# A change to a kernel

A Trainium2 kernel in Tile. Each change is traced through the code before it is run; then its result is given, and at the end why.

## The inputs

From the reference program:

~~~python
kernel_name = 'mk_hybrid_d1_jaxref_r4_5c9068'
~~~

The reference program's inputs, by name, type and shape:

~~~text
L0_attn_a_x: float32 [4, 1024, 256]
L0_attn_a_ln_gamma: float32 [256]
L0_attn_a_ln_beta: float32 [256]
L0_attn_a_w_qkv: float32 [256, 768]
L0_attn_a_b_qkv: float32 [768]
L0_attn_a_w_out: float32 [256, 256]
L0_attn_a_b_out: float32 [256]
L0_attn_b_Wk: float32 [64, 256]
L0_attn_b_Wv: float32 [64, 256]
L0_attn_b_Wq: float32 [64, 256]
L0_attn_b_Wo: float32 [256, 64]
L0_attn_b_ckw: float32 [64, 4]
L0_attn_b_ckb: float32 [64]
L0_attn_b_cvw: float32 [64, 4]
L0_attn_b_cvb: float32 [64]
L0_attn_b_cqw: float32 [64, 4]
L0_attn_b_cqb: float32 [64]
L0_attn_b_mW1: float32 [64, 64]
L0_attn_b_mW2: float32 [64, 64]
L0_attn_b_aW: float32 [64, 256]
L0_attn_b_ab: float32 [64]
L0_attn_b_eW: float32 [64, 256]
L0_attn_b_eb: float32 [64]
L0_attn_b_tW: float32 [64, 256]
L0_attn_b_tb: float32 [64]
L0_attn_b_norm_g: float32 [256]
L0_attn_b_gW: float32 [256, 256]
L0_attn_b_gb: float32 [256]
L0_ffn_weight: float32 [256, 256]
~~~

## The kernel

This version passes the check below. Parts that the changes do not touch are left out, as marked.

~~~python
from collections import deque
from contextlib import ExitStack
import concourse.bass as bass
import concourse.tile as tile
from concourse import mybir
from concourse.masks import make_identity
from concourse._compat import with_exitstack
F32 = mybir.dt.float32
AF = mybir.ActivationFunctionType
ALU = mybir.AluOpType
AX = mybir.AxisListType
PSUM = bass.MemoryType.PSUM
DRAM = bass.MemoryType.DRAM
P = 128
B, S, C = 4, 1024, 256
NT = S // P
H, HD = 16, 16
SL = 32
NG = H // 4
KR = HD + 1
VW = 8 * KR + SL - KR
D = 64
# ... lines 23 to 34 stand in the diff
    drp = ctx.enter_context(tc.tile_pool(name="drp", bufs=2, space=DRAM))
    ident = keep.tile([P, P], F32, name="ident")
    make_identity(nc, ident)
    nhalf = keep.tile([P, 8], F32, name="nhalf")
    G.memset(nhalf, -0.5)
    X = keep.tile([P, B, NT, C], F32, name="X")
    ffn = keep.tile([P, 2, C], F32, name="ffn")
    wo = keep.tile([P, 2, C], F32, name="wo")
    dq = [drk.tile([C, S], F32, name=f"dq{b}") for b in range(B)]
    dk = [drk.tile([C, S], F32, name=f"dk{b}") for b in range(B)]
    dv = [drk.tile([2, P, NT, VW], F32, name=f"dv{b}") for b in range(B)]
    dh = [drk.tile([P, 2, B, P], F32, name=f"dh{c}") for c in range(NT)]
    dzer = drk.tile([NG, N5], F32, name="dzer")
# ... lines 48 to 51 left out
        G.tensor_tensor(out=r[:, :n], in0=t[:, :n], in1=nhalf[:, :n], op=ALU.pow)
# ... lines 53 to 64 left out
    def norm_apply(dst, src, rn, n):
        r, nb = rn
        for i in range(n):
            A.activation(dst[i], src[i], AF.Identity, scale=r[:, i : i + 1], bias=nb[:, i : i + 1])
    def ffn_add(ps, hT):
        for cc in range(2):
            T.matmul(ps, lhsT=hT[:, cc, :], rhs=ffn[:, cc, :], start=cc == 0, stop=cc == 1)
# ... lines 72 to 75 left out
    cst = ctx.enter_context(tc.tile_pool(name="cst2", bufs=1))
    wvk = cst.tile([P, 2, P], F32, name="wvk")
    wqq = cst.tile([P, 2, P], F32, name="wqq")
    wae = cst.tile([P, 2, P], F32, name="wae")
    wt = cst.tile([P, 2, D], F32, name="wt")
    woT = cst.tile([D, C], F32, name="woT")
    gwT = cst.tile([P, 2, C], F32, name="gwT")
    gb_bc = cst.tile([P, C], F32, name="gb_bc")
    cw_vk = cst.tile([P, 5], F32, name="cw_vk")
    cw_qq = cst.tile([P, 5], F32, name="cw_qq")
    b_ae = cst.tile([P, 1], F32, name="b_ae")
    b_t = cst.tile([P, 1], F32, name="b_t")
    off = cst.tile([P, 2], F32, name="off")
    ident4 = cst.tile([P, 4, P], F32, name="ident4")
    oa = cst.tile([D, P], F32, name="oa")
    oe = cst.tile([P, P], F32, name="oe")
# ... lines 92 to 99 stand in the diff
    stp = ctx.enter_context(tc.tile_pool(name="stp", bufs=2))
    xsp = ctx.enter_context(tc.tile_pool(name="xsp", bufs=1))
    def new_state(c):
        s1 = stp.tile([P, B, 2, D], F32, tag="s1", name=f"s1_{c}")
        s2 = stp.tile([P, B, D], F32, tag="s2", name=f"s2_{c}")
        w2 = stp.tile([D, B, D], F32, tag="w2", name=f"w2_{c}")
        return s1, s2, w2
    state = new_state(0)
    slp = ctx.enter_context(tc.tile_pool(name="slp", bufs=1))
# ... lines 109 to 115 stand in the diff
        return pools["m"].tile(shape, F32, tag="m", name=name)
    kslots = [slp.tile([P, S], F32, name=f"kslot{i}") for i in range(5)]
    qslots = [slp.tile([P, N5], F32, name=f"qslot{i}") for i in range(3)]
    ngs = [slp.tile([P, SL], F32, name=f"ng{i}") for i in range(2)]
    def extra(t):
        return t.rearrange("(i r) n -> i r n", r=SL)[:, HD, :]
    units = [
        (k, b, tuple(range(g, g + N5 // w)))
        for k, (t0, w) in enumerate(BLOCKS)
        for b in range(B)
        for g in range(0, NG, N5 // w)
    ]
    U = len(units)
    vals, kS, qS, aS = {}, {}, {}, {}
    k_slot = {}
    for u, (k, b, gs) in enumerate(units):
        for e in range(len(gs)):
            k_slot[u, e] = len(k_slot) % len(kslots)
    def load_keys(u, groups):
        if u >= U:
            return
        k, b, gs = units[u]
        for e in groups:
            if e >= len(gs) or (u, e) in kS:
                continue
            kt = kS[u, e] = kslots[k_slot[u, e]]
            for i in range(4):
                h = 4 * gs[e] + i
                nc.sync.dma_start(kt[SL * i : SL * i + HD, :], dk[b][HD * h : HD * h + HD, :])
    def load_queries(u):
        if u >= U or u in qS:
            return
        k, b, gs = units[u]
        t0, w = BLOCKS[k]
        q = qS[u] = qslots[u % 3]
        nc.sync.dma_start(extra(q), dzer)
        for e, g in enumerate(gs):
            for i in range(4):
                h = 4 * g + i
                nc.sync.dma_start(
                    q[SL * i : SL * i + HD, e * w : (e + 1) * w], dq[b][HD * h : HD * h + HD, t0 : t0 + w]
                )
    def load_values(u):
        k, b, gs = units[u]
# ... lines 160 to 163 left out
    def maxima(u, n, pr):
        k, b, gs = units[u]
# ... lines 166 to 169 left out
        ps = pools["s"].tile([P, 2, N5], F32, tag="s", name=f"mx_{u}_{n}_{pr}")
        for e in range(2):
            o = SL * (2 * pr + e)
            T.matmul(
                ps[:, e, :], lhsT=qS[u][o : o + SL, j * P : (j + 1) * P],
                rhs=kt[o : o + SL, hf * N5 : (hf + 1) * N5], start=True, stop=True,
            )
        V.tensor_reduce(nms[u][:, hf, 2 * pr : 2 * pr + 2, j], ps, AX.X, ALU.max, negate=True)
    def maxima_rows(u):
# ... lines 179 to 187 left out
        for i in range(4):
            nc.sync.dma_start(
                qS[u][SL * i + HD : SL * i + KR, :].rearrange("o (j k r) -> o j k r", k=4, r=SL),
                d[:, 4 * i : 4 * i + 4, :].rearrange("k j r -> j k r").unsqueeze(0),
            )
    pts = {}
    def scores(u, kc, pr):
        k, b, gs = units[u]
        w = BLOCKS[k][1]
        ps = pools["s"].tile([P, 2, N5], F32, tag="s", name=f"sc_{u}_{kc}_{pr}")
        for g in range(len(gs)):
            for e in range(2):
                o = SL * (2 * pr + e)
# ... lines 201 to 204 left out
        pt = pts[u, kc, pr] = ptp.tile([P, 2, N5], F32, tag="pt", name=f"pt_{u}_{kc}_{pr}")
        A.activation(pt, ps, AF.Exp, scale=1.0 / HD**0.5)
    avs = {}
    def weigh(u, kc, parts):
        k, b, gs = units[u]
        if kc == 0 and parts[0] == 0:
            avs[u] = avp.tile([P, N5], F32, tag="av", name=f"av_{u}")
        v = vals[k, b, gs[0] // 2]
        w = N5 // 2
# ... lines 214 to 222 left out
        if kc == NT - 1 and parts[-1] == 1:
            a = pools["a"].tile([P, N5], F32, tag="a", name=f"a_{u}")
            V.tensor_copy(a, avs[u])
            for e, g in enumerate(gs):
                wb = BLOCKS[k][1]
                aS[k, b, g] = a[:, e * wb : (e + 1) * wb]
    xs_of = {}
    def finish(b, t):
        k = max(i for i, (t0, w) in enumerate(BLOCKS) if t0 <= t * P)
        o = t * P - BLOCKS[k][0]
        n = f"{b}_{t}"
        tp = mps([P, H, SL], f"tp_{n}")
        for g in range(NG):
            T.transpose(
                tp[:, 4 * g : 4 * g + 4, :].rearrange("p h s -> p (h s)"), aS[k, b, g][:, o : o + P], ident
# ... lines 238 to 283 stand in the diff
        tps = mps([P, P], f"tps_{n}")
# ... lines 285 to 309 stand in the diff
                    o = (2 * c + b) * P
                    T.matmul(ps[:, c, :, b], lhsT=w[:, o : o + P], rhs=ot, start=True, stop=True)
            c0 = BLOCKS[k][0] // P + h
# ... lines 313 to 319 stand in the diff
        return t
    hids = {}
    def chunk(c, box):
        wk, lp = pools["wk"], pools["lp"]
        full = [P, B, P]
        def work(name):
            return wk.tile(full, F32, tag="w", name=f"{name}_{c}")
        def own(name, shape=full, tag=None):
            return lp.tile(shape, F32, tag=tag or name, name=f"{name}_{c}")
        hidT = hids[c]
        def projected(w, name):
            ps = mps(full, f"{name}_{c}")
# ... lines 332 to 335 left out
        for what, w, cw in (("vk", wvk, cw_vk), ("qq", wqq, cw_qq)):
            ps = projected(w, f"{what}ps")
            r = wk.tile([P, B, P + 3], F32, tag="w", name=f"r{what}_{c}")
# ... lines 339 to 341 left out
                G.tensor_copy(r[:, :, 0:3], carry[what])
            A.copy(r[:, :, 3:], ps)
            carry[what] = small.tile([P, B, 3], F32, tag=f"cy{what}", name=f"cy{what}_{c}", bufs=2)
            G.tensor_copy(carry[what], r[:, :, P : P + 3])
            y = got[what] = own(what)
            A.activation(y, r[:, :, 0:P], AF.Identity, scale=cw[:, 0:1], bias=cw[:, 4:5])
            for j in range(1, 4):
# ... lines 349 to 360 stand in the diff
        nat = own("nat")
        A.copy(nat, ps)
        sq = wk.tile([P, B, D], F32, tag="w", name=f"sqk_{c}")
# ... lines 364 to 370 stand in the diff
        A.activation(oma, pa, AF.Identity, bias=off[:, 0:1])
        pe = mps(full, f"pe_{c}")
        T.matmul(flat(pe), lhsT=oe[D:, :], rhs=flat(sg)[D:, :], start=True, stop=True)
        eta = own("eta", tag="m2")
        A.activation(eta, pe, AF.Identity, bias=off[:, 1:2])
        V.tensor_copy(fe[:, :, 0:1], eta[:, :, 0:1])
        V.tensor_copy(x1[D:, :, 0:1], oma[D:, :, 0:1])
# ... lines 378 to 383 left out
            )
        scan(x1, eta, fe, slice(0, D))
        au1 = own("au1")
        scan(au1, oma, x1)
        au2 = own("au2")
        nc.sync.dma_start(au2[:D], au1[D:])
        nc.sync.dma_start(au2[D:], au1[:D])
# ... lines 391 to 400 stand in the diff
        for b in range(B):
            T.matmul(ps[:, b, :], lhsT=vk[D:, b, :], rhs=qq[D:, b, :], start=True, stop=True)
        kqm = own("kqm")
        V.tensor_mul(kqm, ps, ms)
        G.tensor_mul(qq, qq, au1)
        last = c + 1 == NT
        if not last:
            lT = small.tile([P, B], F32, tag="lT", name=f"lT_{c}")
            G.tensor_copy(lT, ls[:, :, P - 1])
            mT = small.tile([P, B], F32, tag="mT", name=f"mT_{c}")
            G.tensor_copy(mT, ms[:, :, P - 1])
            kl = own("kl")
# ... lines 413 to 432 stand in the diff
            T.matmul(zT[:, b, :], lhsT=s1[D:, b, 0, :], rhs=vk[D:, b, :], start=True, stop=True)
        aT = own("aT", [D, B, P])
        A.activation(aT, zT, AF.Tanh, scale=0.5)
        V.scalar_tensor_tensor(out=aT, in0=aT, scalar=1.0, in1=zT, op0=ALU.add, op1=ALU.mult)
        zn = mps([P, B, D], f"zn_{c}")
        for b in range(B):
            T.matmul(zn[:, b, :], lhsT=vk[D:, b, :], rhs=s1[D:, b, 0, :], start=True, stop=True)
        dra = own("dra", [P, 3, B, D])
        sn = own("sn", [P, B, D])
        A.activation(sn, zn, AF.Tanh, scale=0.5)
        V.scalar_tensor_tensor(out=dra[:, 2], in0=sn, scalar=1.0, in1=zn, op0=ALU.add, op1=ALU.mult)
# ... lines 444 to 451 stand in the diff
        rT = own("rT", [D, B, P], tag="sq")
        V.scalar_tensor_tensor(out=rT, in0=prT, scalar=0.5, in1=vk[:D], op0=ALU.mult, op1=ALU.subtract)
        prn = mps([P, B, D], f"prn_{c}")
        for b in range(B):
            T.matmul(prn[:, b, :], lhsT=aT[:, b, :], rhs=s2[:D, b, :], start=True, stop=True)
# ... lines 457 to 463 stand in the diff
        V.scalar_tensor_tensor(out=dra[:, 0], in0=t1, scalar=1.0, in1=da, op0=ALU.add, op1=ALU.mult)
        sq = own("sq", [P, 3, B, D])
        A.activation(sq, dra, AF.Square)
        ss = small.tile([P, 3, B], F32, tag="ss", name=f"ss_{c}")
        V.tensor_reduce(ss, sq, AX.X, ALU.add)
        n2 = small.tile([P, B], F32, tag="n2", name=f"n2_{c}")
        V.tensor_mul(n2, ss[:, 0, :], kk)
# ... lines 471 to 473 left out
        G.tensor_tensor(out=n2, in0=n2, in1=nhalf[:, :B], op=ALU.pow)
        wt_ = small.tile([P, B], F32, tag="wt", name=f"wt_{c}")
        V.scalar_tensor_tensor(out=wt_, in0=n2, scalar=1.0, in1=thn[:, c, :], op0=ALU.min, op1=ALU.mult)
        dzw = own("dzw", [P, B, 2, D])
        wb = wt_.unsqueeze(2).to_broadcast([P, B, D])
        V.tensor_mul(dzw[:, :, 0, :], dra[:, 0], wb)
        G.tensor_copy(dzw[:, :, 1, :], dzw[:, :, 0, :])
        rw = own("rw", [P, B, D])
        V.tensor_mul(rw, dra[:, 1], wb)
        if not last:
# ... lines 484 to 492 stand in the diff
            for b in range(B):
                T.matmul(p2[:, b, :], lhsT=d2[:, b, :], rhs=s2[:, b, :], start=True, stop=False)
                T.matmul(p2[:, b, :], lhsT=al[:, b, :], rhs=rw[:, b, :], start=False, stop=True)
            A.copy(after[1], p2)
            p1 = mps([P, B, D], f"p1_{c}")
            for b in range(B):
                T.matmul(p1[:, b, :], lhsT=d1[:, b, :], rhs=s1[:, b, 0, :], start=True, stop=False)
# ... lines 500 to 506 stand in the diff
            T.matmul(
                hp_[:, b, :], lhsT=dzw[:, b].rearrange("p e o -> p (e o)"), rhs=kqm[:, b, :], start=False, stop=True
            )
        h = own("h", tag="m1")
        A.activation(h, hp_, AF.Tanh, scale=0.5)
        V.scalar_tensor_tensor(out=h, in0=h, scalar=1.0, in1=hp_, op0=ALU.add, op1=ALU.mult)
        hau = own("hau", tag="m2")
        G.tensor_mul(hau, h, au2)
        if not last:
            pw = mps([D, B, D], f"pw_{c}")
            for b in range(B):
# ... lines 518 to 538 stand in the diff
        o2 = op.tile([P, B, C], F32, tag="o2", name=f"o2_{c}")
        gt = op.tile([P, B, C], F32, tag="gt", name=f"gt_{c}")
        ss = small.tile([P, B], F32, tag="oss", name=f"oss_{c}")
        for b in range(B):
            ps = mps([P, 2, C], f"ops_{c}_{b}")
            T.matmul(ps[:, 0, :], lhsT=ret[:, b, :], rhs=woT, start=True, stop=True)
            for cc in range(2):
                T.matmul(ps[:, 1, :], lhsT=hidT[:, cc, b, :], rhs=gwT[:, cc, :], start=cc == 0, stop=cc == 1)
# ... lines 547 to 553 stand in the diff
                out=gt[:, b, :], in0=o2[:, b, :], scalar=r[:, b : b + 1], in1=gt[:, b, :], op0=ALU.mult, op1=ALU.mult
# ... lines 555 to 579 stand in the diff
            for cc in range(2):
                ps = mps([P, P], f"{name}{cc}")
                T.transpose(ps[:, :rows], src[:rows, cc * P : (cc + 1) * P], ident[:rows, :rows])
                V.tensor_copy(dst[:, cc, :], ps[:, :rows])
        with nc.allow_non_contiguous_dma(reason="small constants"):
            for t, w_, b_, r in (
                (cw_vk, cvw, cvb, slice(0, D)), (cw_vk, ckw, ckb, slice(D, P)),
                (cw_qq, cqw, cqb, slice(0, D)), (cw_qq, cqw, cqb, slice(D, P)),
            ):
                nc.sync.dma_start(t[r, 0:4], w_)
# ... lines 590 to 594 left out
            ng_bc = sp.tile([P, C], F32, name="ng_bc")
            nc.sync.dma_start(ng_bc, row(norm_g))
            nc.sync.dma_start(gb_bc, row(gb))
        G.tensor_mul(gb_bc, gb_bc, ng_bc)
        G.tensor_scalar(b_ae, b_ae, 0.5, None, ALU.mult)
        for n, (dst, lo, hi) in enumerate(((wvk, Wv, Wk), (wqq, Wq, Wq), (wae, aW, eW))):
            t = sp.tile([P, C], F32, tag="nat", name=f"nat{n}")
# ... lines 602 to 612 stand in the diff
        nc.sync.dma_start(gn, gW.rearrange("(oc p) i -> p oc i", p=P))
        for oc in range(2):
            o = slice(oc * P, (oc + 1) * P)
            ps = mps([P, P], f"wops{oc}")
            T.transpose(ps[:D, :], wn[:, oc, :], ident)
            V.tensor_copy(woT[:, o], ps[:D, :])
            for ic in range(2):
# ... lines 620 to 626 stand in the diff
        G.memset(oe, 0.45 / D)
        G.memset(ot, 0.0)
        G.memset(ot[:D, 0:1], 1.0 / D)
        G.memset(ot[D:, 1:2], 1.0 / D)
        G.memset(off[:, 0:1], 0.95)
# ... lines 632 to 646 stand in the diff
        G.memset(m2, 0.0)
        nc.sync.dma_start(m1[:, D:], mW1)
        nc.sync.dma_start(m2[:, :D], mW2)
        s1, s2, w2 = state
        ps1 = mps([P, D], "m1ps")
        T.transpose(ps1, m1, ident[:D, :D])
# ... lines 653 to 665 stand in the diff
            wg = cst1.tile([P, 2, 3 * C], F32, name="wg")
            bqk = cst1.tile([P, 4], F32, name="bqk")
            bo = cst1.tile([P, C], F32, name="bo")
            lnp = s1_.enter_context(tc.tile_pool(name="lnp", bufs=2))
            hTp = s1_.enter_context(tc.tile_pool(name="hTp", bufs=1))
            cmp_ = s1_.enter_context(tc.tile_pool(name="cmp", bufs=4))
            vtp = s1_.enter_context(tc.tile_pool(name="vtp", bufs=1))
            xts = {}
            def load_x(b, hf):
                t = lnp.tile([P, 4, C], F32, tag="x", name=f"x_{b}_{hf}")
                nc.sync.dma_start(t, x[b, hf * N5 : (hf + 1) * N5, :].rearrange("(n p) c -> p n c", p=P))
# ... lines 677 to 680 left out
            zer = lnp.tile([NG, N5], F32, tag="h", name="zer")
# ... lines 682 to 691 left out
            with tc.tile_pool(name="set", bufs=1) as sp, tc.tile_pool(name="setp", bufs=2, space=PSUM) as spp:
                raw = sp.tile([P, 2, 3 * C], F32, name="raw")
                A.dma_start(raw, w_qkv.rearrange("(cc p) n -> p cc n", p=P))
                fw = sp.tile([P, 2, C], F32, name="fw")
# ... lines 696 to 699 left out
                bor = sp.tile([P, C], F32, name="bor")
                with nc.allow_non_contiguous_dma(reason="small constants"):
                    nc.sync.dma_start(gam, ln_gamma.rearrange("(cc p) -> p cc", p=P))
                    nc.sync.dma_start(bet, ln_beta.rearrange("(cc p) -> p cc", p=P))
                    nc.sync.dma_start(bqr, b_qkv[: 2 * C].rearrange("(n p) -> p n", p=P))
                    nc.sync.dma_start(bvT, b_qkv[2 * C :].rearrange("(n p) -> p n", p=P))
                    A.dma_start(bor, row(b_out))
                A.dma_start(wo, w_out.rearrange("(cc p) n -> p cc n", p=P))
                A.dma_start(fw, ffn_w.rearrange("(oc p) i -> p oc i", p=P))
# ... lines 709 to 720 left out
                G.tensor_copy(bvb, bvT.unsqueeze(2).to_broadcast([P, 2, P]))
                ps = spp.tile([P, C], F32, tag="fps", name="bops")
# ... lines 723 to 729 left out
                tot = spp.tile([P, 1], F32, tag="tot", name="tot", bufs=1)
                T.matmul(tot, lhsT=ones, rhs=asum, start=True, stop=True)
                sc = sp.tile([P, 3], F32, name="sc")
                V.tensor_scalar(sc[:, 0:1], tot, 1.0 / (C * C), 1e-5, ALU.mult, ALU.max)
                V.tensor_scalar(sc[:, 1:2], sc[:, 0:1], 0.5, None, ALU.mult)
                V.tensor_scalar(sc[:, 2:3], sc[:, 0:1], -0.5, None, ALU.mult)
                pos = sp.tile([P, 2, C], F32, name="pos")
# ... lines 737 to 739 left out
                for ic in range(2):
                    ps = spp.tile([P, C], F32, tag="fps", name=f"fps{ic}")
                    for oc in range(2):
                        T.transpose(ps[:, oc * P : (oc + 1) * P], pos[:, oc, ic * P : (ic + 1) * P], ident)
# ... lines 744 to 749 left out
            def project(b):
                hT = hTp.tile([P, 2, S], F32, tag="hT", name=f"hT_{b}")
                for hf in range(2):
                    if (b, hf) not in xts:
                        load_x(b, hf)
                    xt = xts[b, hf]
                    h = lnp.tile([P, 4, C], F32, tag="h", name=f"h_{b}_{hf}")
                    st = small.tile([P, 4, 6], F32, tag="ln_st", name=f"st_a{b}{hf}")
                    mv = small.tile([P, 4, 2], F32, tag="ln_mv", name=f"mv_a{b}{hf}")
                    r = small.tile([P, 6, 4], F32, tag="rr", name=f"rr_a{b}{hf}")
                    for i in range(4):
# ... lines 761 to 767 stand in the diff
                    G.tensor_mul(r[:, 2, :], r[:, 2, :], mv[:, :, 1])
                    G.tensor_scalar(r[:, 2, :], r[:, 2, :], EPS_LN, None, ALU.add)
# ... lines 770 to 788 stand in the diff
                    G.tensor_add(Xh, Xh, h)
                for n in (0, 2, 1, 3):
                    dst = (dq if n < 2 else dk)[b][(n % 2) * P : (n % 2) * P + P, :]
                    for hf in range(2):
                        o = slice(hf * N5, (hf + 1) * N5)
                        ps = mps([P, N5], f"cps_{b}_{n}_{hf}")
                        for cc in range(2):
                            T.matmul(
                                ps, lhsT=wg[:, cc, n * P : (n + 1) * P], rhs=hT[:, cc, o], start=cc == 0, stop=cc == 1
                            )
# ... lines 799 to 805 stand in the diff
                    ps = mps([P, 2, C], f"vps_{b}_{i}")
                    for e in range(2):
                        o = (i + e) * P
                        for cc in range(2):
                            T.matmul(
                                ps[:, e, :], lhsT=hT[:, cc, o : o + P], rhs=wg[:, cc, 2 * C :],
                                start=cc == 0, stop=cc == 1,
                            )
                    for e in range(2):
# ... lines 815 to 856 stand in the diff
                pend = None
                if todo:
                    mu, n = todo[0]
                    maxima(mu, n, 1 - pr)
                    if pr == 1:
                        todo.popleft()
                        if n == NT - 1:
                            pend = mu
                if u is not None:
                    scores(u, kc, pr)
                if pend is not None:
                    maxima_rows(pend)
            late = None
            def unit(u, halves):
                nonlocal late
                for kc in range(NT):
                    if kc == 0:
# ... lines 874 to 881 stand in the diff
                            load_values(u + 1)
                    for pr in range(2):
                        half(u, kc, pr)
                        if late is not None:
                            if halves:
                                weigh(*late, (pr,))
                            elif pr == 1:
                                weigh(*late, (0, 1))
                            if pr == 1 and late[1] == NT - 1:
                                ended(late[0])
                        yield pr
                    late = (u, kc)
                    if kc == NT - 2:
                        room_for(u)
            box = {"state": state}
# ... lines 897 to 915 stand in the diff
                pools["m"] = ph.enter_context(tc.tile_pool(name="mps", bufs=1, space=PSUM))
                sp2 = ph.enter_context(tc.tile_pool(name="set2", bufs=1))
                for u in range(2):
                    load_queries(u)
                    load_keys(u, (0,))
                load_values(0)
# ... lines 922 to 970 stand in the diff
_INS = [f'L0_attn_a_{n}' for n in _A] + [f'L0_attn_b_{n}' for n in _B] + ['L0_ffn_weight']
_OUTS = [((B, S, C), 'float32')]
def kernel(**inputs):
    import numpy as _np
    import concourse.bacc as _bacc
    import concourse.tile as _tile
    from concourse import mybir as _mybir
    from concourse.bass_utils import run_bass_kernel_spmd as _run
    nc = _bacc.Bacc("TRN2", target_bir_lowering=False, num_devices=1)
    arrays, args = {}, []
    for name in _INS:
        a = _np.ascontiguousarray(inputs[name])
        arrays[f"in_{name}_dram"] = a
        args.append(nc.dram_tensor(f"in_{name}_dram", a.shape, _mybir.dt.from_np(a.dtype), kind="ExternalInput").ap())
    for i, (shape, dtype) in enumerate(_OUTS):
        dt = _mybir.dt.from_np(_np.dtype(dtype))
        args.append(nc.dram_tensor(f"out_{i}_dram", shape, dt, kind="ExternalOutput").ap())
    with _tile.TileContext(nc) as tc:
        tile_hybrid(tc, *args)
# ... lines 990 to 992 left out
~~~

## The check

Each version is built for the chip and then run in the instruction-level simulator with its race detector on. The run must end, and the outputs must be finite and agree with the reference within bounds. A version can fail by a data race, a semaphore race, a deadlock, NaN or inf, wrong values, a read of memory that it has not written, or a refusal by the build. The simulator fills memory that was never written with NaN and refuses most reads of bytes that still belong to an earlier tile. Tile gives a tile its slot at its first write; tiles of one tag take their slots in the order in which the code first writes them, while other ready work may be reordered; a deadlock over slots is found when the kernel is built.

## Change 1, to the kernel above

~~~diff
--- before.py
+++ after.py
@@ -23,12 +23,22 @@
 N5 = 512
 EPS_LN = 1e-5
 BLOCKS = ((0, 512), (512, 256), (768, 256))
+class Counted:
+    def __init__(self, engine):
+        self.engine, self.columns = engine, 0
+    def matmul(self, out, **kw):
+        self.columns += max(2 * out.free_size(), 240)
+        self.engine.matmul(out, **kw)
+    def transpose(self, out, *args):
+        self.columns += max(2 * out.free_size(), 240)
+        self.engine.transpose(out, *args)
 @with_exitstack
 def tile_hybrid(ctx: ExitStack, tc: tile.TileContext, x, ln_gamma, ln_beta, w_qkv, b_qkv, w_out, b_out,
                 Wk, Wv, Wq, Wo, ckw, ckb, cvw, cvb, cqw, cqb, mW1, mW2, aW, ab, eW, eb, tW, tb,
                 norm_g, gW, gb, ffn_w, out):
     nc = tc.nc
-    V, G, A, T = nc.vector, nc.gpsimd, nc.scalar, nc.tensor
+    V, G, A = nc.vector, nc.gpsimd, nc.scalar
+    T = Counted(nc.tensor)
     keep = ctx.enter_context(tc.tile_pool(name="keep", bufs=1))
     small = ctx.enter_context(tc.tile_pool(name="small", bufs=4))
     drk = ctx.enter_context(tc.tile_pool(name="drk", bufs=1, space=DRAM))
@@ -92,8 +102,6 @@
     ot = cst.tile([P, 2], F32, name="ot")
     j1 = cst.tile([P, P], F32, name="j1")
     j2 = cst.tile([P, P], F32, name="j2")
-    k1 = cst.tile([P, P], F32, name="k1")
-    k2 = cst.tile([P, P], F32, name="k2")
     thn = cst.tile([P, NT, B], F32, name="thn")
     fe = cst.tile([P, B, P], F32, name="fe")
     x1 = cst.tile([P, B, P], F32, name="x1")
@@ -109,7 +117,7 @@
     vp = ctx.enter_context(tc.tile_pool(name="vp", bufs=2))
     ngp = ctx.enter_context(tc.tile_pool(name="ngp", bufs=2))
     ptp = ctx.enter_context(tc.tile_pool(name="ptp", bufs=4))
-    epp = ctx.enter_context(tc.tile_pool(name="epp", bufs=2))
+    epp = ctx.enter_context(tc.tile_pool(name="epp", bufs=1))
     avp = ctx.enter_context(tc.tile_pool(name="avp", bufs=1, space=PSUM))
     pools = {"a": ctx.enter_context(tc.tile_pool(name="asp", bufs=8))}
     def mps(shape, name):
@@ -238,46 +246,44 @@
             )
         rd = small.tile([P, H], F32, tag="rd", name=f"rd_{n}")
         V.reciprocal(rd, tp[:, :, 0])
-        at = epp.tile([P, H, HD], F32, tag="at", name=f"at_{n}")
+        at = epp.tile([P, H, HD], F32, tag=f"at{t % 2}", name=f"at_{n}")
         V.tensor_tensor(out=at, in0=tp[:, :, 1:KR], in1=rd.unsqueeze(2).to_broadcast([P, H, HD]), op=ALU.mult)
-        yield
+        yield 1
         tq = mps([P, 2, P], f"tq_{n}")
         for cc in range(2):
             T.transpose(tq[:, cc, :], at[:, 8 * cc : 8 * cc + 8, :].rearrange("p h d -> p (h d)"), ident)
-        aT = epp.tile([P, 2, P], F32, tag="tT", name=f"aT_{n}")
+        aT = epp.tile([P, 2, P], F32, tag=f"tT{t % 2}", name=f"aT_{n}")
         A.copy(aT, tq)
-        yield
+        yield 1
         po = mps([P, C], f"po_{n}")
         for cc in range(2):
             T.matmul(po, lhsT=aT[:, cc, :], rhs=wo[:, cc, :], start=cc == 0, stop=cc == 1)
         Xi = X[:, b, t, :]
         V.tensor_add(Xi, Xi, po)
         r = norm_stats([Xi], 1, f"c{n}")
-        hn = epp.tile([P, C], F32, tag="hn", name=f"hn_{n}")
+        hn = epp.tile([P, C], F32, tag=f"hn{t % 2}", name=f"hn_{n}")
         norm_apply([hn], [Xi], r, 1)
-        yield
-        yield
+        yield 2
         th = mps([P, 2, P], f"th_{n}")
         for cc in range(2):
             T.transpose(th[:, cc, :], hn[:, cc * P : (cc + 1) * P], ident)
-        hnT = epp.tile([P, 2, P], F32, tag="tT", name=f"hnT_{n}")
+        hnT = epp.tile([P, 2, P], F32, tag=f"tT{t % 2}", name=f"hnT_{n}")
         A.copy(hnT, th)
-        yield
+        yield 1
         pf = mps([P, C], f"pf_{n}")
         ffn_add(pf, hnT)
         V.tensor_add(Xi, Xi, pf)
         r = norm_stats([Xi], 1, f"d{n}")
-        hd = epp.tile([P, C], F32, tag="hn", name=f"hd_{n}")
+        hd = epp.tile([P, C], F32, tag=f"hn{t % 2}", name=f"hd_{n}")
         norm_apply([hd], [Xi], r, 1)
-        yield
-        yield
+        yield 2
         tg = mps([P, 2, P], f"tg_{n}")
         for cc in range(2):
             T.transpose(tg[:, cc, :], hd[:, cc * P : (cc + 1) * P], ident)
-        hdT = epp.tile([P, 2, P], F32, tag="tT", name=f"hdT_{n}")
+        hdT = epp.tile([P, 2, P], F32, tag=f"tT{t % 2}", name=f"hdT_{n}")
         A.copy(hdT, tg)
         nc.sync.dma_start(dh[t][:, :, b, :], hdT)
-        yield
+        yield 1
         if k not in xs_of:
             xs_of[k] = xsp.tile([P, BLOCKS[k][1] // P, 2, P], F32, tag="xs", name=f"xs_{k}")
         hf = slice(D * (b // 2), D * (b // 2) + D)
@@ -285,25 +291,24 @@
         for cc in range(2):
             T.matmul(tps[hf, :], lhsT=wt[:, cc, :], rhs=hdT[:, cc, :], start=cc == 0, stop=cc == 1)
         A.activation(xs_of[k][hf, o // P, b % 2, :], tps[hf, :], AF.Identity, bias=b_t[hf])
-        yield
+        yield 1
     carry = {}
     def theta(k):
         xs = xs_of.pop(k)
         n = BLOCKS[k][1] // P
         for h in range(0, n, 2):
             xh = xs[:, h : h + 2].rearrange("p c b t -> p (c b t)")
-            u = pools["th"].tile([P, N5], F32, tag="u", name=f"u_{k}_{h}")
+            u = pools["wk"].tile([P, N5], F32, tag="w", name=f"u_{k}_{h}")
             V.scalar_tensor_tensor(out=u, in0=xh, scalar=-1.0, in1=xh, op0=ALU.mult, op1=ALU.min)
             A.activation(u, u, AF.Exp)
-            w = pools["th"].tile([P, N5], F32, tag="w", name=f"w_{k}_{h}")
+            w = pools["wk"].tile([P, N5], F32, tag="w", name=f"w_{k}_{h}")
             V.tensor_scalar(w, u, 1.0, None, ALU.add)
-            yield
+            yield 1
             V.scalar_tensor_tensor(out=u, in0=w, scalar=-1.0, in1=u, op0=ALU.add, op1=ALU.subtract)
             A.activation(w, w, AF.Ln)
             G.tensor_sub(w, w, u)
             V.scalar_tensor_tensor(out=w, in0=xh, scalar=0.0, in1=w, op0=ALU.max, op1=ALU.add)
-            yield
-            yield
+            yield 2
             ps = mps([P, 2, 2, 2], f"thp_{k}_{h}")
             for c in range(2):
                 for b in range(2):
@@ -313,7 +318,7 @@
             V.tensor_scalar(
                 thn[:, c0 : c0 + 2, :], ps.rearrange("p c h b -> p c (h b)"), -0.01, None, ALU.mult
             )
-            yield
+            yield 1
     def load_hid(c):
         t = pools["hid"].tile([P, 2, B, P], F32, tag="hid", name=f"hid_{c}")
         nc.sync.dma_start(t, dh[c])
@@ -349,12 +354,12 @@
                 V.scalar_tensor_tensor(
                     out=y, in0=r[:, :, j : j + P], scalar=cw[:, j : j + 1], in1=y, op0=ALU.mult, op1=ALU.add
                 )
-            yield
+            yield 1
         vk, qq = got["vk"], got["qq"]
         ps = projected(wae, "aeps")
         sg = work("sg")
         A.activation(sg, ps, AF.Tanh, bias=b_ae, scale=0.5)
-        yield
+        yield 1
         ps = mps(full, f"natp_{c}")
         for b in range(B):
             T.transpose(ps[:, b, :], vk[:, b, :], ident)
@@ -364,7 +369,7 @@
         G.tensor_mul(sq, nat[:, :, D:], nat[:, :, D:])
         kk = small.tile([P, B], F32, tag="kk", name=f"kk_{c}")
         V.tensor_reduce(kk, sq, AX.X, ALU.add)
-        yield
+        yield 1
         pa = mps(full, f"pa_{c}")
         T.matmul(flat(pa), lhsT=oa, rhs=flat(sg)[:D, :], start=True, stop=True)
         oma = own("oma", tag="m1")
@@ -391,10 +396,10 @@
         el = small.tile([P, B], F32, tag="el", name=f"el_{c}")
         with nc.allow_non_contiguous_dma(reason="a column"):
             nc.sync.dma_start(el[D:, :], x1[:D, :, P - 1])
-        yield
+        yield 1
         ls = work("ls")
         scan(ls, eta, ident4)
-        yield
+        yield 1
         ms = own("ms")
         scan(ms, oma, ls)
         ps = mps(full, f"kqp_{c}")
@@ -413,20 +418,16 @@
             for t, o in ((lT, 0), (mT, D)):
                 G.tensor_mul(kl[:, :, o : o + D], nat[:, :, D:], t.unsqueeze(2).to_broadcast([P, B, D]))
             ds = []
-            for name, j, au, k, xe in (
-                ("d1", j1, au1, k1, x1[:, :, P - 1 : P]), ("d2", j2, au2, k2, el.unsqueeze(2))
-            ):
+            for name, j, au, xe in (("d1", j1, au1, x1[:, :, P - 1 : P]), ("d2", j2, au2, el.unsqueeze(2))):
                 d = own(name)
                 t = work(f"{name}t")
                 h = slice(0, D) if name == "d1" else slice(D, P)
                 G.tensor_mul(d, j.unsqueeze(1).to_broadcast(full), au[:, :, P - 1 : P].to_broadcast(full))
-                G.tensor_mul(
-                    t[h], k.unsqueeze(1).to_broadcast(full)[h], xe[h].to_broadcast([D, B, P])
-                )
+                G.tensor_mul(t[h], ident.unsqueeze(1).to_broadcast(full)[h], xe[h].to_broadcast([D, B, P]))
                 G.tensor_add(d[h], d[h], t[h])
                 ds.append(d)
             d1, d2 = ds
-        yield
+        yield 1
         s1, s2, w2 = box["state"]
         zT = mps([D, B, P], f"zT_{c}")
         for b in range(B):
@@ -444,8 +445,7 @@
         t1 = own("t1", [P, B, D])
         V.scalar_tensor_tensor(out=t1, in0=sn, scalar=-1.0, in1=dra[:, 2], op0=ALU.add, op1=ALU.mult)
         V.scalar_tensor_tensor(out=t1, in0=t1, scalar=-0.5, in1=sn, op0=ALU.mult, op1=ALU.add)
-        yield
-        yield
+        yield 2
         prT = mps([D, B, P], f"prT_{c}")
         for b in range(B):
             T.matmul(prT[:, b, :], lhsT=s2[:D, b, :], rhs=aT[:, b, :], start=True, stop=True)
@@ -457,7 +457,7 @@
         V.scalar_tensor_tensor(
             out=dra[:, 1], in0=prn, scalar=0.5, in1=nat[:, :, :D], op0=ALU.mult, op1=ALU.subtract
         )
-        yield
+        yield 1
         da = mps([P, B, D], f"da_{c}")
         for b in range(B):
             T.matmul(da[:, b, :], lhsT=rT[:, b, :], rhs=w2[:, b, :], start=True, stop=True)
@@ -484,9 +484,7 @@
             al = work("al")
             for t, o in ((mT, 0), (lT, D)):
                 G.tensor_mul(al[:, :, o : o + D], dra[:, 2], t.unsqueeze(2).to_broadcast([P, B, D]))
-        yield
-        yield
-        yield
+        yield 3
         if not last:
             after = new_state(c + 1)
             p2 = mps([P, B, D], f"p2_{c}")
@@ -500,7 +498,7 @@
                 T.matmul(p1[:, b, :], lhsT=kl[:, b, :], rhs=dzw[:, b, 0, :], start=False, stop=True)
             V.tensor_copy(after[0][:, :, 0, :], p1)
             A.copy(after[0][:, :, 1, :], p1)
-            yield
+            yield 1
         hp_ = mps(full, f"hp_{c}")
         for b in range(B):
             T.matmul(hp_[:, b, :], lhsT=s1[:, b].rearrange("p e o -> p (e o)"), rhs=qq[:, b, :], start=True, stop=False)
@@ -518,21 +516,20 @@
                 T.transpose(pw[:, b, :], after[1][:D, b, :], ident[:D, :D])
             A.copy(after[2], pw)
             box["state"] = after
-        yield
-        yield
+        yield 2
         ah = mps(full, f"ah_{c}")
         for b in range(B):
             T.matmul(ah[:, b, :], lhsT=aT[:, b, :], rhs=h[:D, b, :], start=True, stop=True)
         ahm = work("ahm")
         V.tensor_mul(ahm, ah, ms)
-        yield
+        yield 1
         rp = mps([D, B, P], f"rp_{c}")
         for b in range(B):
             T.matmul(rp[:, b, :], lhsT=s2[:, b, :], rhs=hau[:, b, :], start=True, stop=False)
             T.matmul(rp[:, b, :], lhsT=rw[:, b, :], rhs=ahm[:, b, :], start=False, stop=True)
         ret = box["ret", c] = pools["op"].tile([D, B, P], F32, tag="ret", name=f"ret_{c}")
         A.activation(ret, rp, AF.Copy, scale=0.5)
-        yield
+        yield 1
     def output(c, box):
         op = pools["op"]
         ret, hidT = box.pop(("ret", c)), hids.pop(c)
@@ -547,7 +544,7 @@
             A.copy(o2[:, b, :], ps[:, 0, :])
             V.tensor_add(gt[:, b, :], ps[:, 1, :], gb_bc)
             A.activation(ps[:, 0, :], o2[:, b, :], AF.Square, accum_out=ss[:, b : b + 1])
-            yield
+            yield 1
         r = rsqrt(ss, B, 1.0 / C, 1e-6, f"o{c}")
         for b in range(B):
             V.scalar_tensor_tensor(
@@ -555,25 +552,22 @@
             )
         Xc = X[:, :, c, :]
         G.tensor_add(Xc, Xc, gt)
-        yield
-        yield
+        yield 2
         xb = [X[:, b, c, :] for b in range(B)]
         rn = norm_stats(xb, B, f"e{c}")
         norm_apply([o2[:, b, :] for b in range(B)], xb, rn, B)
-        yield
-        yield
-        yield
+        yield 3
         for b in range(B):
             ps = mps([P, 2, P], f"oth_{c}_{b}")
             for cc in range(2):
                 T.transpose(ps[:, cc, :], o2[:, b, cc * P : (cc + 1) * P], ident)
-            hT = epp.tile([P, 2, P], F32, tag="tT", name=f"ohT_{c}_{b}")
+            hT = op.tile([P, 2, P], F32, tag="hT", name=f"ohT_{c}_{b}", bufs=2)
             A.copy(hT, ps)
-            yield
+            yield 1
             pf = mps([P, C], f"opf_{c}_{b}")
             ffn_add(pf, hT)
             V.tensor_add(gt[:, b, :], X[:, b, c, :], pf)
-            yield
+            yield 1
         nc.sync.dma_start(out[:, c * P : (c + 1) * P, :].rearrange("b p c -> p b c"), gt)
     def memory_setup(sp):
         def transposed(dst, src, rows, name):
@@ -602,11 +596,11 @@
             nc.sync.dma_start(t[:D, :], lo)
             nc.sync.dma_start(t[D:, :], hi)
             transposed(dst, t, P, f"wps{n}")
-            yield
+            yield 1
         tn = sp.tile([D, C], F32, tag="nat", name="tn")
         nc.sync.dma_start(tn, tW)
         transposed(wt, tn, D, "wpst")
-        yield
+        yield 1
         wn = sp.tile([P, 2, D], F32, name="wn")
         nc.sync.dma_start(wn, Wo.rearrange("(oc p) i -> p oc i", p=P))
         gn = sp.tile([P, 2, C], F32, name="gn")
@@ -620,7 +614,7 @@
                 ps = mps([P, P], f"gwps{oc}{ic}")
                 T.transpose(ps, gn[:, oc, ic * P : (ic + 1) * P], ident)
                 V.tensor_tensor(out=gwT[:, ic, o], in0=ps, in1=ng_bc[:, o], op=ALU.mult)
-            yield
+            yield 1
         for i in range(4):
             G.tensor_copy(ident4[:, i, :], ident)
         G.memset(oa, -0.05 / D)
@@ -632,15 +626,13 @@
         G.memset(off[:, 1:2], 0.5)
         G.memset(fe, 0.0)
         G.memset(x1, 0.0)
-        for t in (j1, j2, k1, k2):
+        for t in (j1, j2):
             G.memset(t, 0.0)
         V.tensor_copy(j1[:D, D:], ident[:D, :D])
         V.tensor_copy(j1[D:, D:], ident[D:, D:])
         V.tensor_copy(j2[:D, :D], ident[:D, :D])
         V.tensor_copy(j2[D:, :D], ident[D:, D:])
-        V.tensor_copy(k1[:D, :D], ident[:D, :D])
-        V.tensor_copy(k2[D:, D:], ident[D:, D:])
-        yield
+        yield 1
         m1 = sp.tile([D, P], F32, name="m1")
         m2 = sp.tile([D, P], F32, name="m2")
         G.memset(m1, 0.0)
@@ -653,13 +645,13 @@
         for b in range(B):
             for e in range(2):
                 V.tensor_copy(s1[:, b, e, :], ps1)
-        yield
+        yield 1
         ps2 = mps([P, D], "m2ps")
         T.transpose(ps2, m2, ident[:D, :D])
         for b in range(B):
             V.tensor_copy(s2[:, b, :], ps2)
             G.tensor_copy(w2[:, b, :], m2[:, :D])
-        yield
+        yield 1
     with tc.manual_schedule(engines={mybir.EngineType.PE}):
         with ExitStack() as s1_:
             cst1 = s1_.enter_context(tc.tile_pool(name="cst1", bufs=1))
@@ -761,7 +753,7 @@
                         V.bn_stats(st[:, i, :], xt[:, i, :])
                         V.bn_aggr(mv[:, i, :], st[:, i, :])
                         if i % 2:
-                            yield
+                            yield 1
                     V.tensor_scalar(r[:, 0, :], mv[:, :, 1], EPS_LN, None, ALU.add)
                     G.tensor_tensor(out=r[:, 1, :], in0=r[:, 0, :], in1=nhalf[:, :4], op=ALU.pow)
                     G.tensor_mul(r[:, 2, :], r[:, 1, :], r[:, 1, :])
@@ -770,19 +762,19 @@
                     G.tensor_tensor(out=r[:, 3, :], in0=r[:, 2, :], in1=nhalf[:, :4], op=ALU.pow)
                     G.tensor_mul(r[:, 4, :], r[:, 1, :], r[:, 3, :])
                     G.tensor_mul(r[:, 5, :], r[:, 2, :], r[:, 3, :])
-                    yield
+                    yield 1
                     for i in range(4):
                         V.tensor_scalar(
                             h[:, i, :], xt[:, i, :], mv[:, i, 0:1], r[:, 4, i : i + 1], ALU.subtract, ALU.mult
                         )
                         if i % 2:
-                            yield
+                            yield 1
                     for cc in range(2):
                         ps = mps([P, N5], f"hps_{b}_{hf}_{cc}")
                         for i in range(4):
                             T.transpose(ps[:, i * P : (i + 1) * P], h[:, i, cc * P : (cc + 1) * P], ident)
                         A.copy(hT[:, cc, hf * N5 : (hf + 1) * N5], ps)
-                        yield
+                        yield 1
                     Xh = X[:, b, 4 * hf : 4 * hf + 4, :]
                     G.tensor_add(Xh, xt, bo.unsqueeze(1).to_broadcast([P, 4, C]))
                     G.tensor_mul(h, h, r[:, 5, :].unsqueeze(2).to_broadcast([P, 4, C]))
@@ -799,7 +791,7 @@
                         c = cmp_.tile([P, N5], F32, tag="c", name=f"c_{b}_{n}_{hf}")
                         A.activation(c, ps, AF.Identity, bias=bqk[:, n : n + 1])
                         nc.sync.dma_start(dst[:, o], c)
-                        yield
+                        yield 1
                 v = vtile
                 vh = v[:, :, :, : 8 * KR].rearrange("p g t (h d) -> p g t h d", d=KR)
                 for i in range(0, NT, 2):
@@ -815,42 +807,51 @@
                         V.tensor_copy(
                             vh[:, :, i + e, :, 1:], ps[:, e, :].rearrange("p (g h d) -> p g h d", g=2, d=HD)
                         )
-                    yield
+                    yield 1
                 for g in range(2):
                     nc.sync.dma_start(dv[b][g], v[:, g])
             with tc.tile_pool(name="mp0", bufs=6, space=PSUM) as mp0:
                 pools["m"] = mp0
                 for _ in project(0):
                     pass
-            queue = deque()
-            soon, outs = deque(), deque()
-            left = {}
-            batch_no = {}
-            def run(gens):
-                while gens:
-                    if next(gens[0], 0) is None:
-                        return True
-                    gens.popleft()
-                return False
-            def run_finish(first=0):
-                while len(queue) > first:
-                    n, k, g = queue[first]
-                    if next(g, 0) is None:
-                        return True
-                    del queue[first]
-                    left[k] -= 1
-                return False
+            lanes = {"memory": [], "outputs": [], "before": [], "even": [], "odd": []}
+            at = {"half": 0, "due": 0.0}
+            left = [B * (w // P) for t0, w in BLOCKS]
+            def start(lane, gen, key=None):
+                lanes[lane].append([gen, at["half"], key])
+            def piece(lane):
+                w = lanes[lane][0]
+                gap = next(w[0], None)
+                if gap is None:
+                    lanes[lane].pop(0)
+                else:
+                    w[1] = at["half"] + gap
+            def beside(columns, most=99):
+                at["half"] += 1
+                at["due"] = min(at["due"] + columns, 2.5 * columns)
+                for lane in lanes:
+                    while lanes[lane] and lanes[lane][0][1] <= at["half"] and most > 0:
+                        if at["due"] <= 0 and lane != "memory":
+                            break
+                        c = T.columns
+                        piece(lane)
+                        at["due"] -= T.columns - c
+                        most -= T.columns > c
+            def through(lane, first=lambda key: True):
+                while lanes[lane] and first(lanes[lane][0][2]):
+                    piece(lane)
             def ended(u):
                 k, b, gs = units[u]
+                def tile_of(t):
+                    yield from finish(b, t)
+                    left[k] -= 1
                 if gs[-1] == NG - 1:
                     t0, w = BLOCKS[k]
                     for t in range(t0 // P, (t0 + w) // P):
-                        queue.append((u, k, finish(b, t)))
+                        start(("even", "odd")[t % 2], tile_of(t), u)
             def room_for(u):
-                while queue and queue[0][0] < u - 7:
-                    run_finish()
-            for k, (t0, w) in enumerate(BLOCKS):
-                left[k] = B * (w // P)
+                for lane in ("even", "odd"):
+                    through(lane, lambda key: key < u - 7)
             todo = deque((u, n) for u in range(U) for n in range(NT))
             LEAD = 3
             def half(u, kc, pr):
@@ -874,8 +875,7 @@
                         load_keys(u + 1, range(1, 4))
                     if kc == 1:
                         if u + 2 < U and units[u + 2][0] == 0 and units[u + 2][1] != units[u + 1][1]:
-                            while run(soon):
-                                pass
+                            through("before")
                         load_queries(u + 2)
                         load_keys(u + 2, (0,))
                         if u + 1 < U:
@@ -897,19 +897,16 @@
             def memory():
                 for k, (t0, w) in enumerate(BLOCKS):
                     while left[k]:
-                        yield False
+                        yield 1
                     c0, c1 = t0 // P, (t0 + w) // P
                     hids[c0] = load_hid(c0)
-                    for _ in theta(k):
-                        yield True
+                    yield from theta(k)
                     for c in range(c0, c1):
-                        while run(outs):
-                            pass
+                        through("outputs")
                         if c + 1 < c1:
                             hids[c + 1] = load_hid(c + 1)
-                        for _ in chunk(c, box):
-                            yield True
-                        outs.append(output(c, box))
+                        yield from chunk(c, box)
+                        start("outputs", output(c, box))
             n0 = sum(1 for k, _, _ in units if k == 0)
             with ExitStack() as ph:
                 pools["s"] = ph.enter_context(tc.tile_pool(name="sps", bufs=3, space=PSUM))
@@ -922,49 +919,33 @@
                 for _ in range(NT + LEAD):
                     half(None, None, 0)
                     half(None, None, 1)
-                others = deque([memory_setup(sp2)])
                 for u in range(n0):
                     if units[u][2][0] == 0 and units[u][1] + 1 < B:
-                        soon.append(project(units[u][1] + 1))
+                        start("before", project(units[u][1] + 1))
+                        if u == 0:
+                            start("before", memory_setup(sp2))
                     for pr in unit(u, True):
-                        run(soon) or run(others) or run_finish()
-                while run(others):
-                    pass
+                        beside(700, 1)
+                through("before")
         with ExitStack() as ph:
             pools["wk"] = ph.enter_context(tc.tile_pool(name="wk", bufs=3))
             pools["lp"] = ph.enter_context(tc.tile_pool(name="lp", bufs=1))
             pools["op"] = ph.enter_context(tc.tile_pool(name="op", bufs=1))
-            pools["th"] = ph.enter_context(tc.tile_pool(name="th", bufs=1))
             pools["hid"] = ph.enter_context(tc.tile_pool(name="hidp", bufs=2))
-            mem = memory()
+            start("memory", memory())
             with tc.tile_pool(name="sps2", bufs=2, space=PSUM) as sps, tc.tile_pool(
                 name="mps2", bufs=3, space=PSUM
             ) as mp2:
                 pools["s"], pools["m"] = sps, mp2
-                busy = False
                 for u in range(n0, U):
-                    for pr in unit(u, False):
-                        if pr == 0 or not busy:
-                            busy = next(mem, False)
-                        if pr == 0 and run(outs):
-                            continue
-                        run_finish()
-                        if not busy:
-                            run_finish(1)
+                    for pr in unit(u, True):
+                        beside(1200)
                 weigh(*late, (0, 1))
                 ended(late[0])
             with tc.tile_pool(name="mps3", bufs=7, space=PSUM) as mp3:
                 pools["m"] = mp3
-                while left[len(BLOCKS) - 1]:
-                    run_finish()
-                    run_finish(1)
-                    run(outs)
-                    next(mem, None)
-                more = True
-                while more or outs:
-                    if more:
-                        more = next(mem, None) is not None
-                    run(outs)
+                while any(lanes.values()):
+                    beside(2000)
 _A = ['x', 'ln_gamma', 'ln_beta', 'w_qkv', 'b_qkv', 'w_out', 'b_out']
 _B = ['Wk', 'Wv', 'Wq', 'Wo', 'ckw', 'ckb', 'cvw', 'cvb', 'cqw', 'cqb', 'mW1', 'mW2', 'aW', 'ab', 'eW', 'eb', 'tW', 'tb',
       'norm_g', 'gW', 'gb']
~~~

### Trace

1. The hunks, in the diff's order.
 - `Counted` wraps `nc.tensor` and sums `max(2 * out.free_size(), 240)` per matmul or transpose.
 - `k1`, `k2` are dropped; `t[h]` is built from `ident`.
 - `epp` goes from 2 buffers to 1, with tags `at`, `tT`, `hn` split by `t % 2`.
 - Every bare `yield` now carries a gap in halves.
 - `theta` takes `u`, `w` from `wk` tag `w` (3 buffers); pool `th` goes.
 - `output` takes `hT` from `op`, `bufs=2`.
 - Queues become lanes: memory, outputs, before, even, odd, driven by `beside` with a column budget `due`.
 - The phase loops call `beside(700, 1)`, `beside(1200)`, `beside(2000)`.

2. `k1` and `k2`. The old `k1[:D]` is the identity in columns 0 to 63 and zero elsewhere, which is `ident[:D]`. The old `k2[D:]` is the identity in columns 64 to 127, which is `ident[D:]`. Only those halves are read through `[h]`. Values are the same.

3. `epp` with one buffer. Is a slot needed before its last reader is issued? One lane runs one `finish` at a time. In it `aT`, `hnT`, `hdT` share a tag, each read by matmuls placed before the next write; `hdT` is read by `tps` before the generator ends. `tile_of(t)` takes `t` as a parameter, so late binding does not arise. Closed.

4. `theta` in `wk`. `u` and `w` are [128,512], and the slot is sized for [128,4,131]. `theta` and `chunk` run one after the other in the memory lane, so their live tiles do not mix. `ot` is written in `memory_setup`, drained by `through("before")`. Closed.

5. `ret`, `o2`, `gt` with one buffer. `through("outputs")` empties the output lane before the next chunk, so `ret` is consumed first. These nested pieces are charged to the memory piece, which matters below.

6. What keeps `a` tiles free? `asp` has 8 buffers, so `a_24` needs a slot from `a_16` to `a_23`. Block 1 units are 16 to 23, two per batch. `a_16` and `a_17` are read by tiles t=4 (even) and t=5 (odd), key 17. `room_for(24)` takes only `key < u - 7`, that is keys below 17, so key 17 is not forced until `room_for(25)`. Everything then depends on the budget.

7. Costs, from printed shapes.
 - A `finish` has 1024, 512, 1024, 512, 1024, 512, 512 with gaps 1, 1, 2, 1, 2, 1, 1.
 - `projected` hides its matmuls; for two 128-row halves over 512 columns it is 2048, however split by batch.
 - A chunk by pieces: 2048, 2048, 2048, 1024, 2048, 0, 1024, 1984, 1984, 960, 3840, 3008, 1024, 2048, in all 25088 over 18 halves.
 - An output is 4 × 1536 + 4 × (512 + 1024) = 12288.
 Each half earns 1200, so a chunk with an output loses about 15800.

8. Phase two, half 1 being unit 16's first. `ended(15)` falls in half 2, with `due` at its cap of 3000. Even and odd each take 9 halves a tile with `due` staying positive (lowest 280), so both finish t=2 and t=3 at half 20 and `left[0]` is 0. Memory starts `theta(0)` at 21, and chunk 0's first piece runs at half 29 from the cap: 952 remains.

9. Chunk 0 by halves: 30 gives 104, 31 gives -744, 32 -568, 33 -1416. `ended(17)` comes at half 34, `due` -216; 35 gives -40; 36 gives -824. Half 37 reaches 376 with memory in its gap of 2: even issues t=4's `tp`, leaving -648, and odd meets `if at["due"] <= 0 and lane != "memory": break`. Half 38 -1432, 39 -1192. Half 40 reaches 8, and even, first in order, takes `tq`: -504. Half 41 reaches 696, even takes `po`: -328. Half 42 pays 3840. Odd's t=5 has issued nothing. The 8 at half 40 is a thin margin: one slightly lower count would leave room for odd at 41.

10. The later trips. At half 47 memory runs output 0 in full plus chunk 1's first piece: -17384. Three chunks and three outputs over halves 47 to 100 leave -4248 + 64800 - 75264 - 36864 = -51576. Memory then idles on `left[1]`. Recovery takes 43 halves, to half 143 with `due` 24, and output 3 in the outputs lane goes ahead of even and odd: -1512. Half 145 reaches 888 and half 146 reaches 552, both taken by outputs.

11. What PE meets there. Unit 25 begins at half 145. Its kc 0, pr 1 step finishes `weigh(24, 7)` and emits `V.tensor_copy(a, avs[u])` into `a_24`. At kc 1 `weigh(25, 0)` first writes `av_25`; `avp` has `bufs=1`, so that matmul waits for the copy out of `av_24`. The copy waits for a slot of tag `a`, and none of `a_16` to `a_23` is free: `a_16` and `a_17` still owe t=5's reads, and later keys have issued nothing in their lanes.

12. Can the t=5 transposes pass the matmul? The block is under `tc.manual_schedule(engines={mybir.EngineType.PE})`, so PE keeps code order, and those transposes are emitted after `weigh(25, 0)`, at the latest through `room_for(25)` at kc 6. The Trainium skill's tensor-engine page likewise says matmuls start and complete in program order. The circle is `av_25`, the copy to `a_24`, `a_16`, t=5's transposes, PE behind `av_25`.

13. Were earlier `a` slots safe? `a_8` is needed in unit 9, and key 3 starts in unit 4. After `through("before")` in unit 6, 30 halves at 700 cover the four tiles' 20480 columns, so t=3's first piece gets out in time. `a_20` needs key 15, done at half 20. Neither closes a circle.

14. Weighing. Values and tags hold; the new pacing is the fault, because `due` can sink without limit while `room_for` arrives one unit late for two-unit keys. By these counts odd starves and the slot circle would be found at build. The doubt lies in the few columns at half 40 and the hidden `projected` lines. Forecast: a deadlock over the slots of tag `a`.

Verdict before the run: it deadlocks (chance of passing: 30 in 100).

### Result

The version deadlocked.

~~~text
DeadlockException: Deadlock detected!
Tile a_24_9624 (needed by I-9625, InstTensorCopy from kernel.py::233) is waiting for a slot of tag 'a' of pool 'asp' (bufs=8); all of that tag's slots are held by a_16_6200, a_17_6588, a_18_7172, a_19_7738, a_20_8198, a_21_8773, a_22_9063, a_23_9335.
Tile v_27_10156 (needed by I-10157, InstDMACopy from kernel.py::170) is waiting for a slot of tag 'v' of pool 'vp' (bufs=2); all of that tag's slots are held by v_25_9350, v_26_9646.
Tile av_25_9659 (needed by I-9660, InstMatmult from kernel.py::31) is waiting for a slot of tag 'av' of pool 'avp' (bufs=1); all of that tag's slots are held by av_24_9363.
If the tiles on a line above must be live at the same time, raise bufs= for their tag or give some of them another tag.
  line 969, in kernel: with _tile.TileContext(nc) as tc:
~~~

## Trying a fix

Steps 6, 11 and 12 found it: `a_24` waits on `a_16` to `a_23`, and `av_25` on `av_24`. `key < u - 7` misses key 17 at `u` 24. The repair must drain every tile that reads unit `u - 8`'s batch.

~~~diff
--- before.py
+++ after.py
@@ -852,5 +852,5 @@
             def room_for(u):
                 for lane in ("even", "odd"):
-                    through(lane, lambda key: key < u - 7)
+                    through(lane, lambda key: u >= 8 and units[key][:2] <= units[u - 8][:2])
             todo = deque((u, n) for u in range(U) for n in range(NT))
             LEAD = 3
~~~

At unit 24 both lanes now issue key 17's tiles before `weigh(24, 7)`, so PE reaches the t=5 transposes first; block 0 gets key 3 at unit 8. The lanes keep their budget. The new risk is order: if even runs several t=6 tiles before odd ends t=5, `xs_2` waits for `theta(1)` while `tps` tiles fill the three PSUM buffers. By the counts both lanes advance nearly together, so a pass is likely. Chance of passing: 85 in 100.

The patched version passed the check.

The run confirms that draining the whole batch of unit `u - 8` removes the deadlock, and that no `xs_2` circle arises here; the patched version was not run on a chip. The patch cures the fault. It issues somewhat more than slot reuse needs: only the first piece of a `finish` reads the `a` tiles, while `through` runs every forced tile to its end. It gives up budget pacing for the tiles it forces. A floor under `at["due"]` is another place to work on, untested and with no firm bound.

## Why change 1 failed

The rule: before the code issues the first PE instruction that waits, directly or through other engines, for the write that reuses a slot, it must have issued every PE read of the tile in that slot, since PE keeps code order under `tc.manual_schedule`. Here that instruction is the first matmul of `weigh(25, 0)`. `ended` queues those reads under the batch's last unit, so the drain has to reach that key; going by batch does so. The earlier kernel had the same threshold in `queue[0][0] < u - 7`, but its `run_finish()` calls had no column budget to stop them.

On a chip. The build stops while the instructions are being ordered, so no program exists and nothing reaches a chip.

The trace in hindsight. The forecast was right, and by the real cause. Steps 6, 11 and 12 decided it and hold; the message prints the slot waits, and the PE order follows from the code. No run tests the `due` values of steps 8 to 10, which rest partly on the left-out lines of `projected`, nor shows that the odd lane starved as counted. Step 7's chunk total recounts to 25088. Step 13's claim that earlier slots were safe fits the message. The patched version passed with the drain's condition as its sole edit, which bears out step 6.

To carry over. When readers of a slotted tile are moved to a budgeted queue, check that the forced drain covers the key under which the oldest slot's readers are queued, here the last unit of a two-unit batch, before the code issues the first PE instruction that waits for the write that reuses that slot.
